# A change to a kernel

A Trainium2 kernel in Tile for eight cores. Each change is traced through the code before it is run; then its result is given, and at the end why.

## The inputs

From the reference program:

~~~python
kernel_name = 'mk_adj_preln_d4_adj_r2_d4028e'
~~~

The reference program's inputs, by name, type and shape, before any split over the cores:

~~~text
x: bfloat16 [3327, 256]
adj: bfloat16 [3327, 3327]
L0_gnn_W: bfloat16 [256, 256]
L0_gnn_a: bfloat16 [512, 1]
L0_gnn_wtrans: bfloat16 [512, 256]
L1_gnn_W: bfloat16 [256, 256]
L1_gnn_b: bfloat16 [256]
L2_gnn_weight: bfloat16 [256, 256]
L3_gnn_t: bfloat16 [1]
L3_gnn_weight: bfloat16 [256, 256]
~~~

## The kernel

This version passes the check below.

~~~python
from contextlib import ExitStack
from concourse import bass, mybir
from concourse.masks import make_identity
ALU = mybir.AluOpType
ACT = mybir.ActivationFunctionType
AX = mybir.AxisListType
BF = mybir.dt.bfloat16
F32 = mybir.dt.float32
I32 = mybir.dt.int32
N = 3327
D = 256
OWN = 416
NT = 4
SZ = [112, 112, 96, 96]
OFF = [0, 112, 224, 320]
KN = [7, 7, 6, 6]
K0 = [0, 7, 14, 20]
NK = 26
TAIL = 6
SH = 2
RING = 6
PW = 416 + SH
EPS = 1e-5
GROUPS = [list(range(8))]
def input_shard_spec():
    return {}
def kernel(tc, ins, outs):
    nc = tc.nc
    x, adj, out = ins["x"], ins["adj"], outs[0]
    with (
        tc.sbuf_pool(name="sb", bufs=1) as sb,
        tc.sbuf_pool(name="wk", bufs=2) as wk,
        tc.psum_pool(name="ps", bufs=1) as ps,
    ):
        def acc_tile(t, shape, dt, nm):
            return ps.tile(shape, dt, name=nm, tag=f"acc{t}")
        def z_tile(shape, dt, nm):
            return ps.tile(shape, dt, name=nm, tag="z", bufs=2)
        def m_tile(shape, dt, nm):
            return ps.tile(shape, dt, name=nm, tag="m", bufs=2)
        def load_rows(eng, pid, dst, src, f, t):
            body = bass.AP(src, 0, [[NK * f, 128], [f, NK - 1], [1, f]])
            kn = KN[t] - (t == 3)
            rows = body[bass.ds(pid * 16, 16), K0[t]:K0[t] + kn, :].rearrange("p a f -> a p f")
            eng.dma_start(out=dst[0:16 * kn, t, 0:f], in_=rows)
            if t == 3:
                tail = bass.AP(src, (NK - 1) * f, [[NK * f, 127], [1, f]])
                last = (pid * OWN + (OWN - 1)) % N
                eng.dma_start(out=dst[80:95, t, 0:f], in_=tail[bass.ds(pid * 16, 15), :])
                eng.dma_start(out=dst[95:96, t, 0:f], in_=src[bass.ds(last, 1), :])
        front = ExitStack()
        front.enter_context(tc.manual_schedule())
        W0 = sb.tile([128, 2, D], BF, name="W0")
        abc = sb.tile([128, 2, D], BF, name="abc")
        xin = sb.tile([128, NT, D], BF, name="xin")
        A = sb.tile([128, NT, 3328], BF, name="A")
        idf = sb.tile([128, 128], F32, name="idf")
        idb = sb.tile([128, 128], BF, name="idb")
        epst = sb.tile([128, 1], F32, name="epst")
        m1t = sb.tile([128, 1], F32, name="m1t")
        onesA = sb.tile([128, 32], BF, name="onesA")
        U2B = sb.tile([128, NK, 32], BF, name="U2B")
        sel = sb.tile([128, 2], F32, name="sel")
        mv = sb.tile([128, NT, 2], F32, name="mv")
        wh1 = sb.tile([128, NT], F32, name="wh1")
        T = sb.tile([128, NK, OWN], BF, name="T")
        PM = sb.tile([128, 2 * NK + RING, PW], BF, name="PM")
        MP, MM = PM[:, 0:NK], PM[:, NK:2 * NK]
        PX = sb.tile([128, NK + RING, OWN], BF, name="PX")
        rxA = sb.tile([128, NK, D + 2], BF, name="rxA")
        rxB = sb.tile([128, NK, D], BF, name="rxB")
        hM = sb.tile([128, NK, D], BF, name="hM")
        warm = hM[:, 0:2, :].rearrange("p k f -> p (k f)")
        nc.vector.memset(warm, 0.0)
        nc.gpsimd.memset(A[:, :, N:N + 1], 0.0)
        nc.scalar.dma_start(out=W0[:], in_=ins["L0_gnn_W"][:, :].rearrange("(b p) f -> p b f", p=128))
        nc.scalar.dma_start(out=abc[:], in_=ins["L0_gnn_a"][:, :].rearrange("(w f) o -> (o w) f", w=2).partition_broadcast(128))
        pid_s = nc.sync.partition_id()
        pid_a = nc.scalar.partition_id()
        pid_g = nc.gpsimd.partition_id()
        load_rows(nc.sync, pid_s, A, adj, N, 0)
        load_rows(nc.scalar, pid_a, xin, x, D, 1)
        load_rows(nc.sync, pid_s, xin, x, D, 0)
        load_rows(nc.sync, pid_s, xin, x, D, 2)
        load_rows(nc.gpsimd, pid_g, xin, x, D, 3)
        for t in range(1, NT):
            load_rows(nc.sync, pid_s, A, adj, N, t)
        nc.scalar.preload_act_table_set("natural_log_exp_and_others")
        def keep_warm(n):
            w = z_tile([128, 512], F32, "warmup")
            for _ in range(n):
                nc.tensor.matmul(w[:], lhsT=warm[:, 0:128], rhs=warm, start=True, stop=True)
        keep_warm(8)
        make_identity(nc, idf[:])
        nc.vector.memset(epst[:], EPS)
        nc.vector.memset(m1t[:], -1.0)
        nc.vector.memset(onesA[:], 0.0)
        nc.vector.memset(onesA[:, 0:1], 1.0)
        nc.vector.memset(mv[:], 1.0)
        nc.gpsimd.memset(wh1[:], 0.0)
        nc.gpsimd.memset(U2B[:], 0.0)
        nc.gpsimd.memset(MP[:, :, 0:1], 1.0)
        nc.gpsimd.memset(MP[:, :, 1:2], 0.0)
        nc.gpsimd.affine_select(out=MP[:, NK - 1, 0:1], in_=MP[:, NK - 1, 0:1], compare_op=ALU.is_ge, fill=0.0, base=126, pattern=[[0, 1]], channel_multiplier=-1)
        class Exchange:
            def __init__(self, dst, w):
                self.dst, self.w = dst, w
                self.es = ExitStack()
                self.cc = self.es.enter_context(tc.collective(replica_groups=GROUPS, shared_outs=[dst[:]], sems=NT))
                self.inc = [0] * NT
            def view(self, t):
                return self.dst[:, K0[t]:K0[t] + KN[t], 0:self.w]
            def send(self, t, src):
                self.inc[t] = self.cc.remote_dma_broadcast_einops(
                    self.view(t), src[:SZ[t], 0:self.w], remote_sem=self.cc.sems[t],
                    repeat="R (a p) f -> S (R p) a f", sizes={"p": 16})
            def finish(self):
                for t in range(NT):
                    self.cc.wait_inc(self.cc.sems[t], self.inc[t], acquire=[self.view(t)])
                self.es.close()
        def cols(t):
            return slice(SH + OFF[t], SH + OFF[t] + SZ[t])
        trs = {}
        def transposes(t, tj, tag):
            s = SZ[t]
            At = A[:s, t, :].rearrange("i (P k) -> i k P", k=NK)
            alloc = {"z": z_tile, "m": m_tile}.get(tag) or (lambda *a: acc_tile(tag, *a))
            pt = alloc([128, KN[tj], s], BF, f"tr{t}_{tj}")
            for a in range(KN[tj]):
                nc.tensor.matmul(pt[:, a, :], lhsT=At[:, K0[tj] + a, :], rhs=idb[:s, :s], is_transpose=True, start=True, stop=True)
            trs[t, tj] = pt
        def evac(t, tj, act=False):
            dst = T[:, K0[tj]:K0[tj] + KN[tj], OFF[t]:OFF[t] + SZ[t]]
            if act:
                nc.scalar.copy(dst, trs[t, tj][:])
            else:
                nc.vector.tensor_copy(dst, trs[t, tj][:])
        def mask(t, tj, eng=None):
            ks = slice(K0[tj], K0[tj] + KN[tj])
            (eng or nc.vector).tensor_scalar(out=MP[:, ks, cols(t)], in0=T[:, ks, OFF[t]:OFF[t] + SZ[t]], scalar1=0.0, scalar2=None, op0=ALU.is_gt)
        def strip_sum(pd, c, first, final, ones, src):
            nc.tensor.matmul(pd[32 * c:32 * c + 32, :], lhsT=ones, rhs=src, start=first, stop=final, tile_position=(0, 32 * c), skip_group_check=True)
        def stat(t):
            st = wk.tile([128, 6], F32, name="st")
            nc.vector.bn_stats(out=st[:SZ[t]], in_=xin[:SZ[t], t, :])
            nc.vector.bn_aggr(out=mv[:SZ[t], t, :], in_=st[:SZ[t]])
        lnv = sb.tile([128, NT], F32, name="lnv")
        rstd = sb.tile([128, NT], F32, name="rstd")
        nmr = sb.tile([128, NT], F32, name="nmr")
        mine0 = sb.tile([128, NT, D + 2], BF, name="mine0")
        own2 = sb.tile([128, NT], F32, name="own2")
        wab = sb.tile([128, 2, D], F32, name="wab")
        def inv_std(p):
            nc.scalar.activation(out=lnv[:, p], in_=mv[:, p, 1], func=ACT.Ln, bias=epst[:])
            nc.scalar.activation(out=rstd[:, p], in_=lnv[:, p], func=ACT.Exp, scale=-0.5)
        def shift(p):
            nc.vector.scalar_tensor_tensor(out=nmr[:, p], in0=mv[:, p, 0], scalar=-1.0, in1=rstd[:, p], op0=ALU.mult, op1=ALU.mult)
        def h0(t):
            s = SZ[t]
            nc.scalar.activation(out=mine0[:s, t, 0:D], in_=xin[:s, t, :], func=ACT.Relu, scale=rstd[:s, t:t + 1], bias=nmr[:s, t:t + 1])
        def dot(t, w, out):
            s = SZ[t]
            junk = wk.tile([128, D], F32, name="junk")
            nc.vector.tensor_tensor_reduce(out=junk[:s], in0=mine0[:s, t, 0:D], in1=wab[:s, w, :], scale=1.0, scalar=0.0, op0=ALU.mult, op1=ALU.add, accum_out=out[:s, t:t + 1])
        def split(p, s):
            hi, lo = mine0[:s, p, D], mine0[:s, p, D + 1]
            nc.vector.tensor_copy(hi, own2[:s, p])
            nc.vector.tensor_tensor(out=lo, in0=own2[:s, p], in1=hi, op=ALU.subtract)
        LO, HI = slice(0, 2), slice(2, 4)
        ex = Exchange(rxA, D + 2)
        wac = sb.tile([128, 2, 2], F32, name="wac")
        for b in range(2):
            for w in range(2):
                junk = wk.tile([128, D], F32, name="junk")
                nc.vector.tensor_tensor_reduce(out=junk[:], in0=W0[:, b, :], in1=abc[:, w, :], scale=1.0, scalar=0.0, op0=ALU.mult, op1=ALU.add, accum_out=wac[:, b, w:w + 1])
        nc.vector.tensor_copy(idb[:], idf[:])
        for w in range(2):
            pw = m_tile([128, D], F32, "pw")
            for b in range(2):
                nc.tensor.matmul(pw[:, b * 128:(b + 1) * 128], lhsT=wac[:, b, w:w + 1].to_broadcast([128, 128]), rhs=idf[:], start=True, stop=True)
            nc.scalar.copy(wab[:, w, :], pw[:])
        wacb = sb.tile([128, 2, 2], BF, name="wacb")
        nc.vector.tensor_copy(wacb[:], wac[:])
        for tj in range(4):
            transposes(0, tj, tj)
        def norms():
            for w in range(2):
                for b in range(2):
                    wcol = wacb[:, b, w:w + 1]
                    nc.tensor.matmul(pn[:, w:w + 1], lhsT=wcol.to_broadcast([128, 128]), rhs=wcol, start=(w == 0 and b == 0), stop=(b == 1), skip_group_check=True)
        pn = m_tile([128, 2], F32, "pn")
        nrm = sb.tile([128, 2], F32, name="nrm")
        lim = sb.tile([128, 1], F32, name="lim")
        fast = sb.tile([128, 1], F32, name="fast")
        sc = sb.tile([128, 1], F32, name="sc")
        fl = sb.tile([1, 1], I32, name="fl")
        xr = sb.tile([128, NT, D], F32, name="xr")
        norms()
        evac(0, 0, True)
        stat(0), stat(1)
        inv_std(LO)
        stat(2)
        shift(LO)
        h0(0), h0(1)
        stat(3)
        inv_std(HI)
        transposes(1, 0, "z")
        transposes(1, 1, "z")
        transposes(1, 2, 0)
        dot(0, 1, own2)
        shift(HI)
        h0(2), h0(3)
        dot(1, 1, own2)
        split(LO, 112)
        mask(0, 0, nc.gpsimd)
        ex.send(0, mine0[:, 0])
        ex.send(1, mine0[:, 1])
        for tj in range(1, 4):
            evac(0, tj, True)
        transposes(1, 3, 1)
        dot(2, 1, own2)
        nc.vector.tensor_copy(nrm[:], pn[:])
        dot(3, 1, own2)
        split(HI, 96)
        ex.send(2, mine0[:, 2])
        ex.send(3, mine0[:, 3])
        nc.vector.scalar_tensor_tensor(out=lim[:], in0=nrm[:, 0:1], scalar=0.64, in1=nrm[:, 1:2], op0=ALU.mult, op1=ALU.add)
        dot(0, 0, wh1)
        nc.vector.tensor_scalar(out=fast[:], in0=lim[:], scalar1=9.4, scalar2=None, op0=ALU.is_le)
        dot(1, 0, wh1)
        nc.vector.tensor_scalar(out=fl[:], in0=fast[0:1], scalar1=0.5, scalar2=None, op0=ALU.is_lt)
        nc.gpsimd.tensor_scalar(out=sc[:], in0=fast[:], scalar1=-0.2, scalar2=None, op0=ALU.mult)
        mask(0, 1, nc.gpsimd)
        dot(2, 0, wh1)
        dot(3, 0, wh1)
        transposes(2, 0, 2)
        transposes(2, 1, 3)
        evac(1, 0)
        evac(1, 2, True), evac(1, 3, True)
        ex.finish()
        w1bc = sb.tile([128, OWN], F32, name="w1bc")
        rho = sb.tile([128, OWN], BF, name="rho")
        pb = m_tile([128, OWN], F32, "pb")
        for t in range(NT):
            s = SZ[t]
            nc.tensor.matmul(pb[:, OFF[t]:OFF[t] + s], lhsT=wh1[:s, t:t + 1].to_broadcast([s, 128]), rhs=idf[:s, :s], start=True, stop=True)
        evac(1, 1)
        mask(1, 0)
        mask(0, 2, nc.gpsimd)
        evac(2, 1, True)
        evac(2, 0)
        transposes(3, 0, "m")
        flag = nc.values_load(fl[0:1, 0:1], min_val=0, max_val=1)
        nc.scalar.copy(w1bc[:], pb[:])
        mask(2, 0)
        transposes(3, 1, "z")
        transposes(2, 2, "z")
        evac(3, 0)
        nc.scalar.activation(out=rho[:], in_=w1bc[:], func=ACT.Exp, scale=0.8)
        nc.vector.tensor_reduce(out=sel[:], in_=idf[:].rearrange("p (c m) -> p m c", m=32)[:, 0:2, :], axis=AX.X, op=ALU.add)
        mask(3, 0)
        Wt = sb.tile([128, 4, D], BF, name="Wt")
        front.close()
        with tc.If(flag > 0):
            Ef = rxB[:].rearrange("p k f -> p (k f)").bitcast(F32)
            Xf = hM[:].rearrange("p k f -> p (k f)").bitcast(F32)
            X = Xf.rearrange("p (P k) -> p P k", k=NK)
            E3 = Ef.rearrange("p (k P) -> p k P", k=NK)
            wh2s = sb.tile([128, NK], F32, name="wh2s")
            ext = sb.tile([128, 2, NT], F32, name="ext")
            top = sb.tile([128, 2, NT], F32, name="top")
            nc.vector.tensor_tensor(out=wh2s[:], in0=rxA[:, :, D], in1=rxA[:, :, D + 1], op=ALU.add)
            nc.vector.tensor_tensor(out=E3, in0=idf[:].unsqueeze(1).to_broadcast([128, NK, 128]), in1=wh2s[:].unsqueeze(2).to_broadcast([128, NK, 128]), op=ALU.mult)
            for k in range(0, NK, 4):
                n = min(4, NK - k)
                pz = z_tile([128, 4, 128], F32, "pz")
                nc.tensor.matmul(pz[:, 0:n, :].rearrange("p k P -> p (k P)"), lhsT=m1t[:].to_broadcast([128, 128]), rhs=Ef[:, 128 * k:128 * (k + n)], start=True, stop=True)
                nc.scalar.activation(out=X[:, :, k:k + n].rearrange("p P k -> p k P"), in_=pz[:, 0:n, :], func=ACT.Copy, scale=-1.0)
            nc.vector.memset(ext[:], 0.0)
            for t in range(NT):
                s = SZ[t]
                for w in range(2):
                    nc.vector.tensor_scalar(out=Ef[:s], in0=A[:s, t, :], scalar1=0.0, scalar2=1.0, op0=ALU.is_gt, op1=ALU.subtract)
                    nc.vector.scalar_tensor_tensor(out=Ef[:s], in0=Ef[:s], scalar=1e30, in1=Xf[:s], op0=ALU.mult, op1=(ALU.add, ALU.subtract)[w])
                    nc.vector.tensor_reduce(out=ext[:s, w, t:t + 1], in_=Ef[:s], axis=AX.X, op=ALU.max)
            for w in range(2):
                nc.vector.tensor_tensor(out=ext[:, w], in0=wh1[:], in1=ext[:, w], op=(ALU.add, ALU.subtract)[w])
                nc.vector.scalar_tensor_tensor(out=top[:, w], in0=ext[:, w], scalar=0.2, in1=ext[:, w], op0=ALU.mult, op1=ALU.max)
            pts = []
            for w in range(2):
                pt = z_tile([128, OWN], F32, "pt")
                for t in range(NT):
                    s = SZ[t]
                    nc.tensor.matmul(pt[:, OFF[t]:OFF[t] + s], lhsT=top[:s, w, t:t + 1].to_broadcast([s, 128]), rhs=idf[:s, :s], start=True, stop=True)
                pts.append(pt)
            for k in range(0, NK, 8):
                n = min(8, NK - k)
                full = [128, n, OWN]
                Eg = Ef[:, 0:n * OWN].rearrange("p (k i) -> p k i", i=OWN)
                Xg = Xf[:, 0:n * OWN].rearrange("p (k i) -> p k i", i=OWN)
                nc.vector.tensor_tensor(out=Eg, in0=w1bc[:].unsqueeze(1).to_broadcast(full), in1=wh2s[:, k:k + n].unsqueeze(2).to_broadcast(full), op=ALU.add)
                nc.vector.scalar_tensor_tensor(out=Eg, in0=Eg, scalar=0.2, in1=Eg, op0=ALU.mult, op1=ALU.max)
                for w, dst in ((0, PX[:, k:k + n, :]), (1, MM[:, k:k + n, SH:])):
                    nc.vector.tensor_tensor(out=Xg, in0=Eg, in1=pts[w][:].unsqueeze(1).to_broadcast(full), op=ALU.subtract)
                    nc.vector.tensor_scalar(out=Xg, in0=Xg, scalar1=(1.0, -1.0)[w], scalar2=0.0, op0=ALU.mult, op1=ALU.min)
                    nc.scalar.activation(out=dst, in_=Xg, func=ACT.Exp)
        body0 = ExitStack()
        body0.enter_context(tc.manual_schedule())
        nc.sync.dma_start(out=Wt[:], in_=ins["L0_gnn_wtrans"][:, :].rearrange("(b p) f -> p b f", p=128))
        W1 = sb.tile([128, 2, D], BF, name="W1")
        nc.sync.dma_start(out=W1[:], in_=ins["L1_gnn_W"][:, :].rearrange("(b p) f -> p b f", p=128))
        W2r = sb.tile([128, 2, D], BF, name="W2r")
        nc.sync.dma_start(out=W2r[:], in_=ins["L2_gnn_weight"][:, :].rearrange("(b p) f -> p b f", p=128))
        W3 = sb.tile([128, 2, D], BF, name="W3")
        nc.sync.dma_start(out=W3[:], in_=ins["L3_gnn_weight"][:, :].rearrange("(b p) f -> p b f", p=128))
        b1 = sb.tile([128, D], BF, name="b1")
        nc.sync.dma_start(out=b1[:], in_=ins["L1_gnn_b"][:].unsqueeze(0).partition_broadcast(128))
        tsb = sb.tile([128, 1], BF, name="tsb")
        nc.sync.dma_start(out=tsb[:], in_=ins["L3_gnn_t"][:].unsqueeze(0).partition_broadcast(128))
        def spread(nm, pd):
            ds = wk.tile([128, OWN], F32, name="ds")
            nc.vector.tensor_copy(ds[:, 0:224], pd[:, 0:224])
            nc.scalar.copy(ds[:, 224:OWN], pd[:, 224:OWN])
            return ds
        def to_columns(nm, ds):
            pr = m_tile([128, NT, 2], F32, "pr" + nm)
            for t in range(NT):
                nc.tensor.matmul(pr[:SZ[t], t, :], lhsT=ds[:, OFF[t]:OFF[t] + SZ[t]], rhs=sel[:], start=True, stop=True)
            return pr
        def collect(nm, pr, res):
            nc.vector.tensor_copy(res[:112, 0:2, :], pr[:112, 0:2, :])
            nc.vector.tensor_copy(res[:96, 2:4, :], pr[:96, 2:4, :])
        rs = sb.tile([128, NT, 2], F32, name="rs")
        dsum = sb.tile([128, NT, 2], F32, name="dsum")
        lnd = sb.tile([128, NT], F32, name="lnd")
        neg = sb.tile([128, NT], F32, name="neg")
        dis = sb.tile([128, NT], F32, name="dis")
        rec = sb.tile([128, NT, 2], F32, name="rec")
        emp = sb.tile([128, NT], F32, name="emp")
        sg2 = sb.tile([128, 2, D], BF, name="sg2")
        Wd = sb.tile([128, 2, D], BF, name="Wd")
        ts = sb.tile([128, 1], F32, name="ts")
        omt = sb.tile([128, 1], F32, name="omt")
        cb = sb.tile([128, D], BF, name="cb")
        nc.gpsimd.memset(rs[:], 1.0)
        nc.gpsimd.memset(dsum[:], 1.0)
        accs = [acc_tile(t, [128, 4, SZ[t] + (SH if t == 0 else 0)], F32, f"y{t}") for t in range(NT)]
        Y0 = [SH, 0, 0, 0]
        def att(k, t):
            s = SZ[t]
            for sg, P, h in ((0, MP, rxA), (1, MM, hM)):
                lo = 0 if (t == 0 and sg == 0) else Y0[t]
                for b in range(2):
                    nc.tensor.matmul(accs[t][:, 2 * sg + b, lo:Y0[t] + s], lhsT=h[:, k, b * 128:(b + 1) * 128], rhs=P[:, k, SH + OFF[t] - Y0[t] + lo:SH + OFF[t] + s], start=(k == 0 and b == 0 and sg == 0), stop=(k == NK - 1), skip_group_check=True)
        wh2 = sb.tile([128, NK], F32, name="wh2")
        nw2 = sb.tile([128, NK], F32, name="nw2")
        v1 = sb.tile([128, NK], F32, name="v1")
        v2 = sb.tile([128, NK], F32, name="v2")
        u2 = sb.tile([128, NK], F32, name="u2")
        def factors(ks):
            nc.vector.tensor_tensor(out=wh2[:, ks], in0=rxA[:, ks, D], in1=rxA[:, ks, D + 1], op=ALU.add)
            nc.scalar.activation(out=U2B[:, ks, 1], in_=wh2[:, ks], func=ACT.Exp, scale=sc[:])
            nc.scalar.activation(out=v1[:, ks], in_=wh2[:, ks], func=ACT.Exp)
            nc.scalar.activation(out=v2[:, ks], in_=wh2[:, ks], func=ACT.Exp, scale=0.2)
            nc.vector.tensor_scalar(out=nw2[:, ks], in0=wh2[:, ks], scalar1=-0.8, scalar2=None, op0=ALU.mult)
            nc.vector.tensor_copy(u2[:, ks], U2B[:, ks, 1])
        def scores(k0):
            for d in range(2):
                k = k0 + d
                nc.scalar.activation(out=PM[:, 2 * NK + k % RING, SH:], in_=w1bc[:], func=ACT.Exp, scale=-0.8, bias=nw2[:, k:k + 1])
                if k % 3 == 2 and k > 6:
                    nc.scalar.activation(out=hM[:, k, :], in_=rxA[:, k, 0:D], func=ACT.Copy, scale=u2[:, k:k + 1])
                else:
                    nc.gpsimd.tensor_scalar(out=hM[:, k, :], in0=rxA[:, k, 0:D], scalar1=u2[:, k:k + 1], scalar2=None, op0=ALU.mult)
        def positive(k):
            nc.vector.tensor_scalar(out=PX[:, NK + k % RING, :], in0=rho[:], scalar1=v1[:, k:k + 1], scalar2=v2[:, k:k + 1], op0=ALU.mult, op1=ALU.max)
        def row_sums(k0):
            for d in range(2):
                strip_sum(pdd, d, k0 == 0, k0 + 2 == NK, onesA[:], MP[:, k0 + d, SH:])
            for d in range(2):
                strip_sum(pdd, 2 + d, k0 == 0, k0 + 2 == NK, U2B[:, k0 + d, :], MM[:, k0 + d, SH:])
        def degrees(ks):
            for k in ks:
                strip_sum(pdr, k % 4, k < 4, k >= NK - 4, onesA[:], T[:, k, :])
        factors(slice(0, 7))
        transposes(3, 2, "m")
        scores(0)
        positive(0), positive(1)
        mask(1, 1)
        evac(3, 1, True)
        transposes(2, 3, "z")
        late = {0: ((2, 1), (3, 1)), 6: ((1, 2),), 8: ((2, 2), (3, 2)), 10: ((0, 3),), 12: ((1, 3),), 14: ((2, 3), (3, 3))}
        back = {0: (2, 2), 2: (3, 2), 4: (2, 3), 6: (3, 3)}
        for k0 in range(0, NK, 2):
            kk, slot = slice(k0, k0 + 2), k0 % RING
            if k0 + 2 < NK:
                scores(k0 + 2)
                positive(k0 + 2), positive(k0 + 3)
            nc.vector.tensor_tensor(out=MM[:, kk, SH:], in0=PM[:, bass.ds(flag * (k0 - NK - slot) + (2 * NK + slot), 2), SH:], in1=MP[:, kk, SH:], op=ALU.min)
            nc.vector.tensor_tensor(out=MP[:, kk, SH:], in0=PX[:, bass.ds(flag * (k0 - NK - slot) + (NK + slot), 2), :], in1=MP[:, kk, SH:], op=ALU.mult)
            for t, tj in late.get(k0, ()):
                mask(t, tj)
            if k0 in back:
                evac(*back[k0], True)
            if k0 < NK - TAIL:
                for k in (k0, k0 + 1):
                    for t in range(NT):
                        att(k, t)
            if k0 == 0:
                factors(slice(7, NK))
                transposes(3, 3, "z")
                pdd = m_tile([128, OWN], F32, "pdd")
            if k0 < NK - TAIL:
                row_sums(k0)
            if k0 == 8:
                pdr = m_tile([128, OWN], F32, "pdr")
            if k0 in (8, 10, 12, 14):
                degrees(range((k0 - 8) * 13 // 4, (k0 - 6) * 13 // 4))
            if k0 == 16:
                nc.scalar.mul(Wt[:, 2:4, :], Wt[:, 2:4, :], -1.0)
                nc.vector.tensor_tensor(out=Wd[:], in0=Wt[:, 0:2, :], in1=Wt[:, 2:4, :], op=ALU.add)
            if k0 == 18:
                nc.scalar.activation(out=sg2[:], in_=W2r[:], func=ACT.Sign)
            if k0 == 22:
                dsr = spread("r", pdr)
        nc.gpsimd.tensor_copy(ts[:], tsb[:])
        nc.gpsimd.tensor_scalar(out=omt[:], in0=ts[:], scalar1=-1.0, scalar2=1.0, op0=ALU.mult, op1=ALU.add)
        def stats(t):
            s = SZ[t]
            st = wk.tile([128, 6], F32, name="st")
            nc.vector.bn_stats(out=st[:s], in_=xr[:s, t, :])
            m2 = wk.tile([128, 2], F32, name="m2", bufs=4)
            nc.vector.bn_aggr(out=m2[:s], in_=st[:s])
            return m2
        def norm_relu(t, m2, bias, dst):
            s = SZ[t]
            lv = wk.tile([128, 3], F32, name="lv")
            nc.scalar.activation(out=lv[:s, 0:1], in_=m2[:s, 1:2], func=ACT.Ln, bias=epst[:s])
            kw = {} if bias is None else {"bias": bias}
            nc.scalar.activation(out=lv[:s, 1:2], in_=lv[:s, 0:1], func=ACT.Exp, scale=-0.5, **kw)
            nc.vector.tensor_scalar(out=lv[:s, 2:3], in0=m2[:s, 0:1], scalar1=lv[:s, 1:2], scalar2=-1.0, op0=ALU.mult, op1=ALU.mult)
            nc.scalar.activation(out=dst, in_=xr[:s, t, :], func=ACT.Relu, scale=lv[:s, 1:2], bias=lv[:s, 2:3])
        def outgoing(nm):
            return wk.tile([128, D], BF, name=nm, tag="mine", bufs=8)
        zs, yts, m2s = {}, {}, {}
        def tail0(t, ks):
            for k in ks:
                att(k, t)
        def take0(t):
            s, y0 = SZ[t], Y0[t]
            yt = wk.tile([128, 4, 112], BF, name="yt")
            nc.scalar.copy(yt[:, 2:4, :s], accs[t][:, 2:4, y0:y0 + s])
            nc.vector.tensor_copy(yt[:, 0:2, :s], accs[t][:, 0:2, y0:y0 + s])
            yts[t] = yt
        def mean_row():
            hm = wk.tile([128, 2], BF, name="hm")
            nc.vector.tensor_scalar(out=hm[:], in0=accs[0][:, 0:2, 0], scalar1=1.0 / N, scalar2=None, op0=ALU.mult)
            pc = m_tile([128, D], F32, "pc")
            for b in range(2):
                nc.tensor.matmul(pc[:], lhsT=hm[:, b:b + 1].to_broadcast([128, 128]), rhs=Wd[:, b, :], start=(b == 0), stop=(b == 1))
            nc.scalar.copy(cb[:], pc[:])
        def project0(t):
            s, yt = SZ[t], yts[t]
            z = z_tile([128, 2, D], F32, "z0")
            dg = dgs[t]
            for sg in (1, 0):
                for b in range(2):
                    nc.tensor.matmul(z[:s, sg, :], lhsT=yt[:, 2 * sg + b, :s], rhs=Wt[:, 2 * sg + b, :], start=(b == 0), stop=(b == 1 and sg == 1), skip_group_check=True)
            nc.tensor.matmul(z[:s, 0, :], lhsT=dg[:s, :s], rhs=cb[:s, :], start=False, stop=True, skip_group_check=True)
            zs[t] = z
        def combine0(t):
            s, z = SZ[t], zs[t]
            u = wk.tile([128, D], F32, name="u")
            nc.scalar.activation(out=u[:s], in_=z[:s, 0, :], func=ACT.Identity, scale=rec[:s, t, 0:1], bias=1.0)
            zz = wk.tile([128, D], F32, name="zz")
            nc.vector.scalar_tensor_tensor(out=zz[:s], in0=z[:s, 1, :], scalar=rec[:s, t, 1:2], in1=u[:s], op0=ALU.mult, op1=ALU.add)
            m2s[t] = zz
        def elu0(t):
            s, zz = SZ[t], m2s[t]
            ez = wk.tile([128, D], F32, name="ez")
            nc.scalar.activation(out=ez[:s], in_=zz[:s], func=ACT.Exp, bias=m1t[:s])
            nc.vector.scalar_tensor_tensor(out=zz[:s], in0=ez[:s], scalar=1.0, in1=zz[:s], op0=ALU.min, op1=ALU.max)
            nc.vector.scalar_tensor_tensor(out=xr[:s, t, :], in0=zz[:s], scalar=-1.0, in1=xin[:s, t, :], op0=ALU.add, op1=ALU.add)
        def final0(t):
            s = SZ[t]
            m = outgoing("mine1")
            norm_relu(t, m2s[t], lnd[:s, t:t + 1], m[:s, :])
            ex.send(t, m)
        ex = Exchange(rxB, D)
        half = NK - TAIL // 2
        early, late = range(NK - TAIL, half), range(half, NK)
        for k0 in range(NK - TAIL, NK, 2):
            row_sums(k0)
            tail0(0, (k0, k0 + 1))
        dsd = spread("d", pdd)
        prr = to_columns("r", dsr)
        tail0(1, early)
        prd = to_columns("d", dsd)
        take0(0)
        collect("d", prd, dsum)
        nc.vector.scalar_tensor_tensor(out=rec[:], in0=dsum[:], scalar=0.0, in1=dsum[:], op0=ALU.is_equal, op1=ALU.add)
        nc.vector.reciprocal(rec[:], rec[:])
        nc.vector.tensor_scalar(out=emp[:], in0=dsum[:, :, 0], scalar1=0.0, scalar2=None, op0=ALU.is_equal)
        collect("r", prr, rs)
        nc.vector.tensor_scalar(out=lnd[:], in0=rs[:, :, 0], scalar1=1e-30, scalar2=None, op0=ALU.max)
        nc.vector.tensor_scalar(out=neg[:], in0=rs[:, :, 0], scalar1=0.0, scalar2=-1e30, op0=ALU.is_le, op1=ALU.mult)
        dgs = []
        for t in range(NT):
            s = SZ[t]
            dg = wk.tile([128, 112], BF, name="dg", bufs=4)
            nc.gpsimd.tensor_scalar(out=dg[:s, :s], in0=idb[:s, :s], scalar1=emp[:s, t:t + 1], scalar2=None, op0=ALU.mult)
            dgs.append(dg)
        mean_row()
        tail0(1, late)
        project0(0)
        nc.scalar.activation(out=lnd[:], in_=lnd[:], func=ACT.Ln)
        combine0(0)
        nc.vector.scalar_tensor_tensor(out=lnd[:], in0=lnd[:], scalar=-0.5, in1=neg[:], op0=ALU.mult, op1=ALU.add)
        take0(1)
        elu0(0)
        tail0(2, early)
        project0(1)
        tail0(2, late)
        combine0(1)
        m2s[0] = stats(0)
        take0(2)
        elu0(1)
        final0(0)
        tail0(3, early)
        project0(2)
        tail0(3, late)
        combine0(2)
        m2s[1] = stats(1)
        take0(3)
        elu0(2)
        final0(1)
        project0(3)
        combine0(3)
        m2s[2] = stats(2)
        elu0(3)
        final0(2)
        m2s[3] = stats(3)
        final0(3)
        nc.scalar.activation(out=dis[:], in_=lnd[:], func=ACT.Exp)
        body0.close()
        ex.finish()
        def layer(nm, rx, finish, extra=None):
            ac = [acc_tile(t, [128, 2, 112], F32, f"{nm}{t}") for t in range(NT)]
            seen = set()
            def passes(tj, ti):
                s = SZ[ti]
                for k in range(K0[tj], K0[tj] + KN[tj]):
                    for b in range(2):
                        nc.tensor.matmul(ac[ti][:, b, :s], lhsT=rx[:, k, b * 128:(b + 1) * 128], rhs=T[:, k, OFF[ti]:OFF[ti] + s], start=(ti not in seen), stop=(k == K0[3] + KN[3] - 1), skip_group_check=True)
                        seen.add(ti)
            for ti in range(NT):
                passes(0, ti)
            passes(1, 0), passes(1, 1), passes(2, 0), passes(3, 0)
            if extra:
                for t in range(NT):
                    extra(t)
            passes(2, 1)
            finish(0, ac)
            passes(3, 1)
            passes(1, 2)
            finish(1, ac)
            passes(2, 2), passes(3, 2)
            passes(1, 3)
            finish(2, ac)
            passes(2, 3), passes(3, 3)
            finish(3, ac)
        def project(t, ac, W, extra=None):
            s = SZ[t]
            yt = wk.tile([128, 4, 112], BF, name="yt")
            if extra is None:
                nc.scalar.copy(yt[:, 0, :s], ac[t][:, 0, :s])
                nc.vector.tensor_copy(yt[:, 1, :s], ac[t][:, 1, :s])
            else:
                nc.vector.scalar_tensor_tensor(out=yt[:, 0:2, :s], in0=ac[t][:, :, :s], scalar=ts[:], in1=extra, op0=ALU.mult, op1=ALU.add)
            z = z_tile([128, D], F32, "z")
            for b in range(2):
                nc.tensor.matmul(z[:s, :], lhsT=yt[:, b, :s], rhs=W[:, b, :], start=(b == 0), stop=(b == 1))
            return z
        ex1 = Exchange(rxA, D)
        def finish1(t, ac):
            s = SZ[t]
            z = project(t, ac, W1)
            zz = wk.tile([128, D], F32, name="zz")
            nc.vector.scalar_tensor_tensor(out=zz[:s], in0=z[:s], scalar=dis[:s, t:t + 1], in1=b1[:s], op0=ALU.mult, op1=ALU.add)
            nc.vector.scalar_tensor_tensor(out=xr[:s, t, :], in0=zz[:s], scalar=0.0, in1=xr[:s, t, :], op0=ALU.max, op1=ALU.add)
            m2 = stats(t)
            m = outgoing("mine2")
            nc.vector.tensor_scalar(out=m[:s, :], in0=xr[:s, t, :], scalar1=m2[:s, 0:1], scalar2=None, op0=ALU.is_gt)
            ex1.send(t, m)
        layer("a1", rxB, finish1)
        ex1.finish()
        W2 = sb.tile([128, 2, D], BF, name="W2")
        pw2 = m_tile([128, 2, D], BF, "pw2")
        for ob in range(2):
            for db in range(2):
                nc.tensor.matmul(pw2[:, db, ob * 128:(ob + 1) * 128], lhsT=sg2[:, ob, db * 128:(db + 1) * 128], rhs=idb[:], is_transpose=True, start=True, stop=True)
        nc.scalar.copy(W2[:], pw2[:])
        ex2 = Exchange(rxB, D)
        mine3 = []
        def finish2(t, ac):
            s = SZ[t]
            z = project(t, ac, W2)
            nc.vector.scalar_tensor_tensor(out=xr[:s, t, :], in0=z[:s], scalar=0.0, in1=xr[:s, t, :], op0=ALU.max, op1=ALU.add)
            m2 = stats(t)
            m = outgoing("mine3")
            norm_relu(t, m2, None, m[:s, :])
            ex2.send(t, m)
            mine3.append(m)
        layer("a2", rxA, finish2)
        ex2.finish()
        hT = [None] * NT
        def own_part(t):
            s = SZ[t]
            ph = m_tile([128, 2, 112], BF, "ph")
            for b in range(2):
                nc.tensor.matmul(ph[:, b, :s], lhsT=mine3[t][:s, b * 128:(b + 1) * 128], rhs=idb[:s, :s], is_transpose=True, start=True, stop=True)
            hT[t] = sb.tile([128, 2, 112], BF, name=f"hT{t}")
            nc.scalar.activation(out=hT[t][:, :, :s], in_=ph[:, :, :s], func=ACT.Copy, scale=omt[:])
        ex3 = Exchange(rxA, D)
        def finish3(t, ac):
            s = SZ[t]
            z = project(t, ac, W3, hT[t][:, :, :s])
            m = outgoing("mine4")
            nc.vector.tensor_tensor(out=m[:s, :], in0=z[:s], in1=xr[:s, t, :], op=ALU.add)
            ex3.send(t, m)
        layer("a3", rxB, finish3, own_part)
        ex3.finish()
        body = bass.AP(out, 0, [[NK * D, 128], [D, NK - 1], [1, D]])
        for t in range(NT):
            kn = KN[t] - (t == 3)
            nc.sync.dma_start(out=body[:, K0[t]:K0[t] + kn, :], in_=rxA[:, K0[t]:K0[t] + kn, 0:D])
        tail = bass.AP(out, (NK - 1) * D, [[NK * D, 127], [1, D]])
        nc.sync.dma_start(out=tail, in_=rxA[:127, NK - 1, 0:D])
~~~

## The check

Each version is built for the chip and then run in the instruction-level simulator with its race detector on. The run must end, and the outputs must be finite and agree with the reference within bounds. A version can fail by a data race, a semaphore race, a deadlock, NaN or inf, wrong values, a read of memory that it has not written, or a refusal by the build. The simulator fills memory that was never written with NaN and refuses most reads of bytes that still belong to an earlier tile. Tile gives a tile its slot at its first write; tiles of one tag take their slots in the order in which the code first writes them, while other ready work may be reordered; a deadlock over slots is found when the kernel is built.

## Change 1, to the kernel above

~~~diff
--- before.py
+++ after.py
@@ -260,7 +260,6 @@
         nc.vector.tensor_reduce(out=sel[:], in_=idf[:].rearrange("p (c m) -> p m c", m=32)[:, 0:2, :], axis=AX.X, op=ALU.add)
         mask(3, 0)
         Wt = sb.tile([128, 4, D], BF, name="Wt")
-        front.close()
         with tc.If(flag > 0):
             Ef = rxB[:].rearrange("p k f -> p (k f)").bitcast(F32)
             Xf = hM[:].rearrange("p k f -> p (k f)").bitcast(F32)
@@ -304,8 +303,6 @@
                     nc.vector.tensor_tensor(out=Xg, in0=Eg, in1=pts[w][:].unsqueeze(1).to_broadcast(full), op=ALU.subtract)
                     nc.vector.tensor_scalar(out=Xg, in0=Xg, scalar1=(1.0, -1.0)[w], scalar2=0.0, op0=ALU.mult, op1=ALU.min)
                     nc.scalar.activation(out=dst, in_=Xg, func=ACT.Exp)
-        body0 = ExitStack()
-        body0.enter_context(tc.manual_schedule())
         nc.sync.dma_start(out=Wt[:], in_=ins["L0_gnn_wtrans"][:, :].rearrange("(b p) f -> p b f", p=128))
         W1 = sb.tile([128, 2, D], BF, name="W1")
         nc.sync.dma_start(out=W1[:], in_=ins["L1_gnn_W"][:, :].rearrange("(b p) f -> p b f", p=128))
@@ -542,7 +539,7 @@
         m2s[3] = stats(3)
         final0(3)
         nc.scalar.activation(out=dis[:], in_=lnd[:], func=ACT.Exp)
-        body0.close()
+        front.close()
         ex.finish()
         def layer(nm, rx, finish, extra=None):
             ac = [acc_tile(t, [128, 2, 112], F32, f"{nm}{t}") for t in range(NT)]
~~~

### Trace

1. The diff, hunk by hunk.
 - Hunk 1 removes `front.close()` before `with tc.If(flag > 0):`. It touches the scope of `tc.manual_schedule()`, and no buffer.
 - Hunk 2 removes `body0 = ExitStack()` and `body0.enter_context(tc.manual_schedule())` after the If. It touches scope only.
 - Hunk 3 turns `body0.close()` into `front.close()`. One manual region now runs from the input loads to the last `final0`, with the If inside it.
 - No shape, index, semaphore or tag changes.

2. Names and contexts. `body0` has no remaining use. `front` is created once, entered once and closed once. The Exchange `ex` was already opened inside `front` and finished there. The second `ex` still opens within the region and finishes after the close. Nothing is left undefined.

3. Does any operand or data dependence change? Tile derives its semaphores from tile accesses, and those are the same. The If writes rxB, hM, PX and MM, and reads rxA, A, wh1 and w1bc. `scores` writes hM and the ring part of PM, and `MM` is read through `bass.ds(flag * ...)`. Each pair still touches the same tiles in the same program order, so hazards stay tracked. No race follows from these lines.

4. What the scope does change is placement. Before, the If stood between two manual regions, outside both written orders, so the scheduler could choose where to put it relative to ready work around it. Now it belongs to the written sequence. Does anything in that sequence need the If to stand elsewhere? Slots are the resource to check.

5. Tag "z" has `bufs=2`. The last z tiles before the If come from `transposes(3, 1, "z")` and `transposes(2, 2, "z")`, which write tr3_1 and tr2_2. Earlier z tiles are the warmup tile, tr1_0 and tr1_1. The last two are read by `evac(1, 0)` and `evac(1, 1)`, both above that point, so tr3_1 and tr2_2 do get the two slots.

6. Who reads tr3_1 and tr2_2? After those transposes the front holds `evac(3, 0)`, the rho activation, the `sel` reduce and `mask(3, 0)`. `evac(3, 0)` reads tr3_0, which has tag "m". The reader of tr3_1 is `evac(3, 1, True)`, after `mask(1, 1)`, below the If. The reader of tr2_2 is `back = {0: (2, 2), ...}`, run as `evac(*back[k0], True)` at k0=0, further below. Both are ScalarE copies.

7. What does the If need? Its loop over k = 0, 4, ..., 24 calls `z_tile([128, 4, 128], F32, "pz")` seven times, and two `pt` tiles follow: nine z tiles in all. The first pz matmul, at k=0, needs a z slot, and both are held. A slot comes free only after `evac(3, 1, True)`.

8. Run the written order on ScalarE: rho Exp, then the If's `activation(... pz ...)`, then `factors`, `scores(0)`, then `evac(3, 1, True)`. The pz activation waits for the pz matmul, the matmul waits for tr3_1's slot, and that slot waits for an evac placed later on the same queue. That is a cycle. The If is one discrete unit, so the evac cannot slip into its middle either. The value of `flag` does not matter, since slots are assigned at build.

9. Is the passing kernel caught by the same cycle? There, pz also follows tr3_1 and tr2_2 in tag order. The evacs do not depend on the If, however: they write T, and the ACT work ahead of them (`factors`, the exponentials of `scores(0)` and `scores(2)`) reads wh2 and w1bc and writes U2B, v1, v2 and the PM ring. DVE's first read of MM is held for the If. A floating If can therefore sit after both evacs on ACT, giving pz its slots. The removed close and reopen lines are what allowed that. The body of `manual_schedule` is not printed; that it keeps written order is taken from its name and its use here.

10. Other tags. For "m", tr3_0 is evacuated before the If and pb is read by the `w1bc` copy, so tr3_2 and pdd can follow. acc0 to acc3 hold tr1_2, tr1_3, tr2_0 and tr2_1, all evacuated before the If. Only "z" is blocked.

11. Weighing. The z cycle is certain at build if the If keeps its written place, and it precedes any numeric effect. A refusal of an If inside a manual region is possible, but no printed line shows one. The forecast is a deadlock over the z slots, found while building.

Verdict before the run: it deadlocks (chance of passing: 15 in 100).

### Result

The version deadlocked.

~~~text
concourse.bass_interp.DeadlockException: Deadlock detected!
Tile pz_412 (needed by I-406, BassTileConditionalBlock from kernel.py::263) is waiting for a slot of tag 'z' of pool 'ps' (bufs=2); all of that tag's slots are held by tr2_2_394, tr3_1_386.
If the tiles on a line above must be live at the same time, raise bufs= for their tag or give some of them another tag.
Core 0, ins I-504, InstDMACopy from kernel.py::306 deadlocked waiting for instruction I-406, BassTileConditionalBlock from kernel.py::263 to start in instruction I-504
Core 0, ins I-506, InstDMACopy from kernel.py::308 deadlocked waiting for instruction I-504, InstDMACopy from kernel.py::306 to start in instruction I-506
Core 0, ins I-508, InstDMACopy from kernel.py::310 deadlocked waiting for instruction I-506, InstDMACopy from kernel.py::308 to start in instruction I-508
Core 0, ins I-510, InstDMACopy from kernel.py::312 deadlocked waiting for instruction I-508, InstDMACopy from kernel.py::310 to start in instruction I-510
Core 0, ins I-512, InstDMACopy from kernel.py::314 deadlocked waiting for instruction I-510, InstDMACopy from kernel.py::312 to start in instruction I-512
Core 0, ins I-514, InstDMACopy from kernel.py::316 deadlocked waiting for instruction I-512, InstDMACopy from kernel.py::314 to start in instruction I-514
Core 0, ins I-527, InstMemset from kernel.py::342 deadlocked waiting for instruction I-406, BassTileConditionalBlock from kernel.py::263 to start in instruction I-527
Core 0, ins I-528, InstMemset from kernel.py::343 deadlocked waiting for instruction I-527, InstMemset from kernel.py::342 to start in instruction I-528
Core 0, ins I-538, InstTensorTensor from kernel.py::358 deadlocked waiting for instruction I-406, BassTileConditionalBlock from kernel.py::263 to start in instruction I-538
Core 0, ins I-539, InstActivation from kernel.py::359 deadlocked waiting for instruction I-538, InstTensorTensor f
~~~

## Trying a fix

Steps 6 to 8 already found this fault: the waiting `pz_412` is the If's first z tile, I-406 is the If, and `tr2_2_394` and `tr3_1_386` are the two holders whose ScalarE copies stand below it. Both copies must precede the If inside the single region.

~~~diff
--- before.py
+++ after.py
@@ -256,4 +256,6 @@
         transposes(3, 1, "z")
         transposes(2, 2, "z")
+        evac(3, 1, True)
+        evac(2, 2, True)
         evac(3, 0)
         nc.scalar.activation(out=rho[:], in_=w1bc[:], func=ACT.Exp, scale=0.8)
@@ -385,8 +387,7 @@
         positive(0), positive(1)
         mask(1, 1)
-        evac(3, 1, True)
         transposes(2, 3, "z")
         late = {0: ((2, 1), (3, 1)), 6: ((1, 2),), 8: ((2, 2), (3, 2)), 10: ((0, 3),), 12: ((1, 3),), 14: ((2, 3), (3, 3))}
-        back = {0: (2, 2), 2: (3, 2), 4: (2, 3), 6: (3, 3)}
+        back = {2: (3, 2), 4: (2, 3), 6: (3, 3)}
         for k0 in range(0, NK, 2):
             kk, slot = slice(k0, k0 + 2), k0 % RING
~~~

Both z slots are read out before the If, so `pz` and the two `pt` tiles can cycle through them. After it, tr2_3 and tr3_3 take z and are copied at k0 = 4 and 6. The moved copies write only T, which the If does not touch, and `mask(3, 1)` and `mask(2, 2)` still follow. The remaining risk is a build limit on an If inside the manual region, or an ordering fault that the deadlock hid; passing is more likely. Chance of passing: 83 in 100.

The patched version passed the check.

The run confirms that the merged region builds and passes with the If inside it; the patched version was not run on a chip. The patch cures the fault, giving up two copies' places below the If. "Both copies must precede the If" is too strong: the If's tiles could instead take the acc tags, whose four tiles are also evacuated above it. While the If stands in the single region, and its tiles and `tr3_1` and `tr2_2`, written above it, all keep tag "z" with two slots, the code does need both copies above the block, because the two `pt` tiles are live together. No run tested either moved copy alone.

## Why change 1 failed

The deciding rule, taken from the message and the code, is that a block kept in its written place, in a region where every engine keeps the written order, can get a slot that an earlier tile still holds only if that tile's last use stands above it. In the passing kernel the same lines stand, but `front.close()` before the If and `body0` after it left the block outside both regions; that it was then placed after the evacuations is likely, not shown.

On a chip. The build stops while the instructions are being ordered, so no program exists and nothing reaches a chip.

On a chip. The build stops while the instructions are being ordered, so no program exists and nothing reaches a chip.

The trace in hindsight. The forecast of a deadlock was right, and steps 5 to 8 decided it. The counts hold on recount: seven `pz`, two `pt`, two held tiles. Step 8 derives the cycle on the ScalarE queue; the message shows the block itself waiting for its slot, with later work waiting for the block. That work includes the load of `Wt` on the sync queue and the memset of `rs` on Pool, and the If's body has no instruction on either, so the written order around the block binds more than ScalarE. Step 1 ends the merged region slightly early: the `dis` activation still stands between the last `final0` and `front.close()`, which does not affect the fault. Step 9 rested on an unprinted body of `manual_schedule` keeping written order; the result supports that for the merged region, while its account of how the passing kernel places the If remains unshown. Step 11's doubt about an If inside a manual region is settled: the patched version keeps it there and passes. Step 10's finding that only "z" blocks agrees with that pass, since the patch changes when z tiles are read and leaves the tags alone.

To carry over. When a change draws a conditional block into a region that keeps written order, list for each pool tag used inside the block the tiles still held at its start, and check that enough of them have their last reader written above the block.
